# A change to a kernel

A Trainium2 kernel in Tile for eight cores. Each change is traced through the code before it is run; then its result is given, and at the end why.

## The reference

~~~python
import numpy as np
import jax
import jax.numpy as jnp
def _softmax(x, axis=-1):
    return jax.nn.softmax(x, axis=axis)
def _gelu(x):
    return jax.nn.gelu(x, approximate=True)
def _silu(x):
    return jax.nn.silu(x)
def _sigmoid(x):
    return jax.nn.sigmoid(x)
def _layernorm(x, axis=-1, eps=1e-5):
    m = jnp.mean(x, axis=axis, keepdims=True)
    v = jnp.var(x, axis=axis, keepdims=True)
    return (x - m) / jnp.sqrt(v + eps)
def _scatter_add(tgt, idx, src, axis=0):
    return tgt.at[idx].add(src)
def _segment_sum(src, seg, n):
    return jax.ops.segment_sum(src, seg, n)
kernel_name = 'mk_adj_preln_d2_adj_128_77babb'
def setup_float32(seed: int = 0):
    np.random.seed(seed)
    _w = jnp.asarray
    def _rec_inputs():
        import jax
        import jax.numpy as jnp
        _gk = jax.random.key(0)
        x = 7.22e-05 + 1 * jax.random.normal(jax.random.fold_in(_gk, 1), (8, 2048, 128), jnp.float32)
        _a = jax.random.bernoulli(jax.random.fold_in(_gk, 2), 0.0078125, (2048, 2048))
        _a = jnp.logical_or(_a, jnp.swapaxes(_a, -1, -2))
        _a = jnp.logical_or(_a, jnp.eye(2048, dtype=bool))
        _af = _a.astype(jnp.float32)
        _af = _af * jax.random.uniform(jax.random.fold_in(_gk, 3), (2048, 2048), jnp.float32, 0.05, 0.000976562)
        adj = _af
        return x, adj
    x, adj = _rec_inputs()
    def _L0_gnn_setup():
        import jax, jax.numpy as jnp
        import numpy as np
        B, N, F_IN, F_OUT, ORDERS = (32, 2048, 128, 128, 2)
        NUM_MATRICES = 2 * ORDERS + 1
        def _cheb_hops(x0, A, orders):
            hops = []
            x1 = jnp.einsum('bnf,nw->bwf', x0, A)
            hops.append(x1)
            xk_1, xk_2 = (x1, x0)
            for _ in range(2, orders + 1):
                x2 = 2.0 * jnp.einsum('bnf,nw->bwf', xk_1, A) - xk_2
                hops.append(x2)
                xk_1, xk_2 = (x2, xk_1)
            return hops
        key = jax.random.key(0)
        k1, k2, k3, k4, k5 = jax.random.split(key, 5)
        X = jax.random.normal(k1, (B, N, F_IN), dtype=jnp.float32)
        A1 = jax.random.uniform(k2, (N, N), dtype=jnp.float32) * (2.0 / N)
        A2 = jax.random.uniform(k3, (N, N), dtype=jnp.float32) * (2.0 / N)
        stdv = 1.0 / np.sqrt(F_OUT)
        Theta1 = jax.random.uniform(k4, (F_IN * NUM_MATRICES, F_OUT), dtype=jnp.float32, minval=-stdv, maxval=stdv)
        bias = jax.random.uniform(k5, (F_OUT,), dtype=jnp.float32, minval=-stdv, maxval=stdv)
        return {'X': X, 'A1': A1, 'A2': A2, 'Theta1': Theta1, 'bias': bias}
    _L0_gnn_all = _L0_gnn_setup()
    _L0_gnn_in = {k: v for k, v in _L0_gnn_all.items() if k in ('Theta1', 'bias', )}
    del _L0_gnn_all
    def _L1_gnn_setup():
        import jax, jax.numpy as jnp
        import numpy as np
        B, N, F_IN, F_OUT = (4, 4096, 128, 128)
        NEG_SLOPE = 0.2
        EDGE_PROB = 0.05
        key = jax.random.key(0)
        kx, ka, kw, ks, kd = jax.random.split(key, 5)
        x = jax.random.normal(kx, (B, N, F_IN), dtype=jnp.float32)
        a = (jax.random.uniform(ka, (N, N)) < EDGE_PROB).astype(jnp.float32)
        a = a.at[jnp.arange(N), jnp.arange(N)].set(1.0)
        bw = float(np.sqrt(6.0 / (F_IN + F_OUT)))
        w = jax.random.uniform(kw, (F_IN, F_OUT), minval=-bw, maxval=bw, dtype=jnp.float32)
        ba = float(np.sqrt(6.0 / (1 + F_OUT)))
        a_src = jax.random.uniform(ks, (F_OUT,), minval=-ba, maxval=ba, dtype=jnp.float32)
        a_dst = jax.random.uniform(kd, (F_OUT,), minval=-ba, maxval=ba, dtype=jnp.float32)
        return {'x': x, 'a': a, 'w': w, 'a_src': a_src, 'a_dst': a_dst}
    _L1_gnn_all = _L1_gnn_setup()
    _L1_gnn_in = {k: v for k, v in _L1_gnn_all.items() if k in ('w', 'a_src', 'a_dst', )}
    del _L1_gnn_all
    return {
        "x": x,
        "adj": adj,
        "L0_gnn_Theta1": _L0_gnn_in["Theta1"],
        "L0_gnn_bias": _L0_gnn_in["bias"],
        "L1_gnn_w": _L1_gnn_in["w"],
        "L1_gnn_a_src": _L1_gnn_in["a_src"],
        "L1_gnn_a_dst": _L1_gnn_in["a_dst"],
    }
def reference_float32(x, adj, L0_gnn_Theta1, L0_gnn_bias, L1_gnn_w, L1_gnn_a_src, L1_gnn_a_dst):
    import jax
    import jax.numpy as jnp
    def _L0_gnn_ref(X, A1, A2, Theta1, bias):
        import jax, jax.numpy as jnp
        import numpy as np
        B, N, F_IN, F_OUT, ORDERS = (32, 2048, 128, 128, 2)
        NUM_MATRICES = 2 * ORDERS + 1
        def _cheb_hops(x0, A, orders):
            hops = []
            x1 = jnp.einsum('bnf,nw->bwf', x0, A)
            hops.append(x1)
            xk_1, xk_2 = (x1, x0)
            for _ in range(2, orders + 1):
                x2 = 2.0 * jnp.einsum('bnf,nw->bwf', xk_1, A) - xk_2
                hops.append(x2)
                xk_1, xk_2 = (x2, xk_1)
            return hops
        xs = [X] + _cheb_hops(X, A1, ORDERS) + _cheb_hops(X, A2, ORDERS)
        x = jnp.stack(xs, axis=2)
        b, n = (X.shape[0], X.shape[1])
        x = x.reshape(b, n, -1)
        out = jax.nn.relu(x @ Theta1 + bias)
        return out
    def _L1_gnn_ref(x, a, w, a_src, a_dst):
        import jax, jax.numpy as jnp
        import numpy as np
        B, N, F_IN, F_OUT = (4, 4096, 128, 128)
        NEG_SLOPE = 0.2
        EDGE_PROB = 0.05
        h = jnp.einsum('bnf,fo->bno', x, w)
        e_src = jnp.einsum('bno,o->bn', h, a_src)
        e_dst = jnp.einsum('bno,o->bn', h, a_dst)
        e = jax.nn.leaky_relu(e_src[:, :, None] + e_dst[:, None, :], negative_slope=NEG_SLOPE)
        mask = (a > 0)[None, :, :]
        e = jnp.where(mask, e, -jnp.inf)
        alpha = jax.nn.softmax(e, axis=-1)
        out = jnp.einsum('bij,bjo->bio', alpha, h)
        return out
    h = jnp.maximum(_layernorm(x, axis=-1), 0.0)
    x = x + _L0_gnn_ref(h, adj, adj, L0_gnn_Theta1, L0_gnn_bias)
    h = jnp.maximum(_layernorm(x, axis=-1), 0.0)
    x = x + _L1_gnn_ref(h, adj, L1_gnn_w, L1_gnn_a_src, L1_gnn_a_dst)
    return x
_drawn_inputs = setup_float32
def setup_float32(seed=0):
    import zlib
    import numpy as np
    out = dict(_drawn_inputs(seed))
    spreads = {}
    factors = {}
    for name, (base, spread) in spreads.items():
        noise = np.random.default_rng([zlib.crc32(name.encode()), seed]).standard_normal(out[name].shape)
        drawn = base * np.exp(spread * noise) if base else spread * noise
        out[name] = jnp.asarray(drawn.astype(out[name].dtype))
    for name, factor in factors.items():
        out[name] = (out[name] * factor).astype(out[name].dtype)
    return out
def setup_inputs():
    return {k: jnp.asarray(v).astype(jnp.bfloat16) for k, v in setup_float32(0).items()}
def reference(**inputs):
    out = reference_float32(**{k: v.astype(jnp.float32) for k, v in inputs.items()})
    return jax.tree.map(lambda v: v.astype(jnp.bfloat16), out)
~~~

## The kernel

This version passes the check below.

~~~python
from concourse import mybir, bass, libnrt
A = mybir.AluOpType
AF = mybir.ActivationFunctionType
BF = mybir.dt.bfloat16
F32 = mybir.dt.float32
E = mybir.EngineType
BIG = -3e38
NEG = {(1, 0)}
NB = 16
EPS = 1e-5
SAFE = 13.0
def input_shard_spec():
    return {"x": (("core_a", "core_b", "hbm"), None, None)}
def route(arm, dst_rank):
    lg = arm.logical - arm.logical % 8 + dst_rank
    lg %= libnrt.TRN2_NUM_CORES_PER_NODE
    pd = libnrt.logical_to_physical_core_id(lg, arm.node_id_4, trn_type="TRN2")
    ps = arm.pa.phys
    pa = libnrt.PhysicalAddress.from_phys(pd)
    assert pd // 8 == ps // 8
    return pa, libnrt.get_dma_mask_from_physical(ps, pd)
def arrivals(arm, dst_rank):
    n = 0
    base = arm.logical - arm.logical % 8
    pd = libnrt.logical_to_physical_core_id((base + dst_rank) % 128, arm.node_id_4, trn_type="TRN2")
    for r in range(1, 8):
        ps = libnrt.logical_to_physical_core_id((base + r) % 128, arm.node_id_4, trn_type="TRN2")
        n += libnrt.get_dma_mask_from_physical(ps, pd).bit_count()
    return n
def kernel(tc, ins, outs):
    nc = tc.nc
    x, adj = ins["x"], ins["adj"]
    out = outs[0]
    pid = nc.partition_id()
    def rows(ap):
        return ap.rearrange("(c p t) f -> p c t f", c=4, t=4)
    evd = nc.dram_tensor("evd", [4, 8, 128, 512], BF)
    groups = [list(range(8))]
    with tc.sbuf_pool(name="sb", bufs=1) as sb, tc.sbuf_pool(name="wk", bufs=3) as wk, \
            tc.psum_pool(name="pp", bufs=2) as pp:
        xs = sb.tile([128, NB, 128], BF, name="xs")
        a2 = [sb.tile([128, 2, 2048], BF, name=f"a{k}") for k in range(NB // 2)]
        a = [a2[k // 2][:, k % 2, :] for k in range(NB)]
        th = sb.tile([128, 5, 128], BF, name="th")
        wext = sb.tile([128, 129], BF, name="wext")
        bias = sb.tile([128, 128], BF, name="bias")
        nc.vector.memset(bias[:], 0.0)
        zer = sb.tile([128, 512], BF, name="zer")
        nc.vector.memset(zer[:], 0.0)
        one0 = sb.tile([128, 128], BF, name="one0")
        nc.vector.memset(one0[:], 0.0)
        nc.vector.memset(one0[0:1, :], 1.0)
        asd = sb.tile([128, 2, 128], BF, name="asd")
        for c in range(4):
            nc.sync.dma_start(out=xs[:, 4 * c:4 * c + 4, :], in_=rows(x[0])[:, c])
        av = rows(adj)
        for k in range(NB):
            nc.sync.dma_start(out=a[k], in_=av[:, k // 4, k % 4])
            if k == 13:
                nc.sync.dma_start(out=th[:], in_=ins["L0_gnn_Theta1"].rearrange("(m f) o -> f m o", m=5))
        nc.sync.dma_start(out=wext[:, 0:128], in_=ins["L1_gnn_w"][:, :])
        nc.sync.dma_start(out=bias[0:1, :], in_=ins["L0_gnn_bias"].rearrange("(a f) -> a f", a=1))
        nc.sync.dma_start(out=asd[:, 0, :], in_=ins["L1_gnn_a_src"].rearrange("(a f) -> a f", a=1).to_broadcast([128, 128]))
        nc.sync.dma_start(out=asd[:, 1, :], in_=ins["L1_gnn_a_dst"].rearrange("(a f) -> a f", a=1).to_broadcast([128, 128]))
        own = sb.tile([128, 2048], BF, name="own")
        nc.sync.dma_start(out=own[:], in_=adj.rearrange("(s t) w -> s t w", t=4)[bass.ds((pid // 4 + 2) * 128, 128), bass.ds(pid % 4, 1), :]
                          .rearrange("s a w -> s (a w)"))
        idn = sb.tile([128, 128], BF, name="idn")
        nc.gpsimd.memset(idn[:], 0.0)
        nc.gpsimd.affine_select(out=idn[:], in_=idn[:], pattern=[[-1, 128]], compare_op=A.not_equal,
                                fill=1.0, base=0, channel_multiplier=1)
        mone = sb.tile([128, 1], F32, name="mone")
        nc.gpsimd.memset(mone[:], -1.0)
        epst = sb.tile([128, 1], F32, name="epst")
        nc.gpsimd.memset(epst[:], EPS)
        def layernorm(src, dst, nd):
            n = src.shape[1]
            st = wk.tile([128, 4, 6], F32, name="st")
            mv = wk.tile([128, 4, 2], F32, name="mv")
            for t in range(n):
                nc.vector.bn_stats(st[:, t, :], src[:, t, :])
                nc.vector.bn_aggr(mv[:, t, :], st[:, t, :])
            rs = wk.tile([128, 4], F32, name="rs")
            nc.scalar.activation(rs[:, 0:n], mv[:, 0:n, 1], AF.Ln, bias=epst[:])
            nc.scalar.activation(rs[:, 0:n], rs[:, 0:n], AF.Exp, scale=-0.5)
            if nd < n:
                nm = wk.tile([128, 4], F32, name="nm")
                nc.vector.scalar_tensor_tensor(nm[:, nd:n], mv[:, nd:n, 0], -1.0, rs[:, nd:n], A.mult, A.mult)
            if nd:
                tmp = wk.tile([128, 4, 128], BF, name="lnt", bufs=2)
                for t in range(nd):
                    nc.vector.tensor_scalar(tmp[:, t, :], src[:, t, :], mv[:, t, 0:1], rs[:, t:t + 1], A.subtract, A.mult)
                nc.vector.tensor_scalar(dst[:, 0:nd, :], tmp[:, 0:nd, :], 0.0, None, A.max)
            for t in range(nd, n):
                nc.scalar.activation(dst[:, t, :], src[:, t, :], AF.Relu, bias=nm[:, t:t + 1], scale=rs[:, t:t + 1])
        nc.scalar.preload_act_table_set("natural_log_exp_and_others")
        h0 = [sb.tile([128, 4, 128], BF, name=f"h0_{c}") for c in range(4)]
        h0T = [sb.tile([128, 8, 128], BF, name=f"h0T_{c}") for c in range(2)]
        with tc.manual_schedule(engines={mybir.EngineType.Activation}):
            for c in range(4):
                layernorm(xs[:, 4 * c:4 * c + 4, :], h0[c][:], 4 if c == 0 else 2)
        t24 = wk.tile([128, 128], F32, name="t24", bufs=1)
        nc.vector.tensor_tensor(t24[:], th[:, 2, :], th[:, 4, :], A.add)
        thA = sb.tile([128, 128], BF, name="thA")
        nc.vector.tensor_tensor(thA[:], th[:, 0, :], t24[:], A.subtract)
        thB = sb.tile([128, 128], BF, name="thB")
        nc.vector.tensor_tensor(thB[:], th[:, 1, :], th[:, 3, :], A.add)
        thC = sb.tile([128, 128], BF, name="thC")
        nc.vector.tensor_scalar(thC[:], t24[:], 2.0, None, A.mult)
        mA = [[sb.tile([128, 4, 512], BF, name=f"mA{jc}{ic}") for ic in range(2)] for jc in range(4)]
        mB = [sb.tile([128, 8, 512], BF, name=f"mB{jc}") for jc in range(4)]
        wv = [a[k].rearrange("p (c q t) -> p c t q", c=4, t=4) for k in range(NB)]
        wo = own[:].rearrange("p (c q t) -> p c t q", c=4, t=4)
        p1T = [sb.tile([128, 512], BF, name=f"p1T{c}") for c in range(4)]
        p1v = [p1T[c][:].rearrange("p (q t) -> p t q", t=4) for c in range(4)]
        with tc.psum_pool(name="p1", bufs=1) as p1:
            acc = [p1.tile([128, 512], F32, name=f"acc{q}") for q in range(4)]
            for w in range(10):
                nc.tensor.matmul(acc[w % 4][:], lhsT=zer[:, 0:128], rhs=zer[:], start=True, stop=True)
            for k in range(NB):
                for q in range(4):
                    nc.tensor.matmul(acc[q][:], lhsT=h0[k // 4][:, k % 4, :], rhs=a[k][:, 512 * q:512 * q + 512],
                                     start=(k == 0), stop=(k == NB - 1))
                if k < 8 and k % 2 == 1:
                    for jc in range(4):
                        pt = pp.tile([128, 4, 256], BF, name="pt")
                        for t in range(4):
                            for kk in range(2):
                                nc.tensor.transpose(pt[:, t, 128 * kk:128 * kk + 128], wv[k - 1 + kk][:, jc, t, :], idn[:])
                        i0 = 128 * ((k - 1) % 4)
                        neg = (jc, k // 4) in NEG
                        nc.vector.tensor_scalar(mA[jc][k // 4][:, :, i0:i0 + 256], pt[:], 0.0, BIG if neg else None,
                                                A.is_le if neg else A.is_gt, *([A.mult] if neg else []))
                if k in (9, 11):
                    h = (k - 9) // 2
                    pt = pp.tile([128, 8, 128], BF, name="pt")
                    for j in range(8):
                        nc.tensor.transpose(pt[:, j, :], h0[2 * h + j // 4][:, j % 4, :], idn[:])
                    nc.scalar.copy(h0T[h][:], pt[:])
            ms = tc.manual_schedule(engines={E.PE, E.DVE, E.Activation, E.Pool})
            ms.__enter__()
            evac = [nc.vector.tensor_copy, nc.scalar.copy]
            Z = h0
            pz = [None] * 4
            def zB(c):
                pz[c] = pp.tile([128, 4, 128], F32, name="pz") if c < 2 else p1.tile([128, 4, 128], F32, name=f"pz{c}", tag=f"acc{c - 2}")
                for t in range(4):
                    nc.tensor.matmul(pz[c][:, t, :], lhsT=h0T[c // 2][:, 4 * (c % 2) + t, :], rhs=thB[:], start=(t == 0), stop=False,
                                     skip_group_check=True)
            def zC(c):
                for t in range(4):
                    nc.tensor.matmul(pz[c][:, t, :], lhsT=p1v[c][:, t, :], rhs=thC[:], start=False, stop=True,
                                     skip_group_check=True)
                evac[c % 2](Z[c][:], pz[c][:])
            own_t = []
            def own_half(h):
                pt = pp.tile([128, 8, 128], BF, name="pt")
                for j in range(8):
                    nc.tensor.transpose(pt[:, j, :], wo[:, 2 * h + j // 4, j % 4, :], idn[:])
                own_t.append(pt)
            for q in range(4):
                evac[q % 2](p1T[q][:], acc[q][:])
            zB(0)
            zB(1)
            own_half(0)
            zC(0)
            zC(1)
            zB(2)
            zB(3)
            zC(2)
            zC(3)
        cc_cm = tc.collective(replica_groups=groups, shared_outs=[m[:] for m in mB] + [evd[:, :, :, :]], sems=8)
        cc = cc_cm.__enter__()
        mo = [sb.tile([128, 512], BF, name=f"mo{jc}") for jc in range(4)]
        def bcast(jc):
            nc.vector.tensor_scalar(mo[jc][:].rearrange("p (a b) -> p a b", a=4), own_t[jc // 2][:, 4 * (jc % 2):4 * (jc % 2) + 4, :], 0.0, None, A.is_gt)
            cc.remote_dma_broadcast_einops(mB[jc][:], mo[jc][:], remote_sem=cc.sems[jc], repeat="R p f -> S p R f")
        bcast(0)
        bcast(1)
        wa = sb.tile([128, 2], F32, name="wa")
        for q in range(2):
            tmp = wk.tile([128, 128], F32, name="wtmp", bufs=1)
            nc.vector.tensor_tensor(tmp[:], wext[:, 0:128], asd[:, q, :], A.mult)
            nc.vector.reduce_sum(wa[:, q:q + 1], tmp[:], axis=mybir.AxisListType.X)
        wsb = sb.tile([128, 128], BF, name="wsb")
        nc.vector.memset(wsb[:], 1.0)
        wsq = sb.tile([128, 4], BF, name="wsq")
        nc.vector.tensor_tensor(wsq[:, 0:2], wa[:], wa[:], A.mult)
        safe = sb.tile([128, 1], F32, name="safe")
        unsafe = sb.tile([128, 1], mybir.dt.int32, name="unsafe")
        flag = []
        def guard():
            pf = pp.tile([128, 2], F32, name="pf", tag="pt")
            nc.tensor.matmul(pf[:], lhsT=wsb[:], rhs=wsq[:, 0:2], start=True, stop=True)
            nc.vector.reduce_sum(safe[:], pf[:], axis=mybir.AxisListType.X)
            nc.vector.tensor_scalar(safe[:], safe[:], SAFE, None, A.is_le)
            nc.vector.tensor_scalar(unsafe[:], safe[:], -1.0, 1.0, A.mult, A.add)
            nc.vector.tensor_scalar(wa[:], wa[:], safe[:], None, A.mult)
            nc.vector.tensor_scalar(wext[:, 0:128], wext[:, 0:128], safe[:], None, A.mult)
            nc.vector.tensor_copy(wext[:, 128:129], wa[:, 1:2])
            nc.vector.tensor_scalar(wsb[:], wsb[:], wa[:, 0:1], None, A.mult)
            flag.append(nc.values_load(unsafe[0:1, 0:1], min_val=0, max_val=1))
        x1all = sb.tile([128, NB, 128], F32, name="x1")
        x1 = [x1all[:, 4 * c:4 * c + 4, :] for c in range(4)]
        hh = [sb.tile([128, 4, 129], BF, name=f"hh{c}") for c in range(4)]
        dq = [sb.tile([128, 4], F32, name=f"dq{c}") for c in range(4)]
        dv = [sb.tile([128, 4], F32, name=f"dv{c}") for c in range(4)]
        r = own[:].rearrange("p (a b) -> p a b", a=4)
        h2T = [p1T[c][:].rearrange("p (a b) -> p a b", a=4) for c in range(4)]
        pzs, lns, sd = {}, {}, {}
        def hop2(g, lo, hi):
            c, h = g // 2, g % 2
            if lo == 0:
                pzs[g] = pp.tile([128, 2, 128], F32, name="pz")
            for m in range(lo, hi):
                t, k = 2 * h + m // 18, m % 18
                o = pzs[g][:, m // 18, :]
                if k < NB:
                    nc.tensor.matmul(o, lhsT=wv[k][:, c, t, :], rhs=Z[k // 4][:, k % 4, :], start=(k == 0), stop=False)
                elif k == NB:
                    nc.tensor.matmul(o, lhsT=h0T[c // 2][:, 4 * (c % 2) + t, :], rhs=thA[:], start=False, stop=False)
                else:
                    nc.tensor.matmul(o, lhsT=one0[:], rhs=bias[:], start=False, stop=True)
        def xv(g):
            return x1[g // 2][:, 2 * (g % 2):2 * (g % 2) + 2, :]
        def post1(g):
            nc.vector.scalar_tensor_tensor(xv(g), pzs[g][:], 0.0, xs[:, 2 * g:2 * g + 2, :], A.max, A.add)
            st = wk.tile([128, 4, 6], F32, name="st")
            mv = wk.tile([128, 4, 2], F32, name="mv")
            for t in range(2):
                nc.vector.bn_stats(st[:, t, :], xv(g)[:, t, :])
            for t in range(2):
                nc.vector.bn_aggr(mv[:, t, :], st[:, t, :])
            rs = wk.tile([128, 4], F32, name="rs")
            lns[g] = mv, rs
        def post1b(g):
            mv, rs = lns[g]
            nc.scalar.activation(rs[:, 0:2], mv[:, 0:2, 1], AF.Ln, bias=epst[:])
            nc.scalar.activation(rs[:, 0:2], rs[:, 0:2], AF.Exp, scale=-0.5)
        def post2(g):
            mv, rs = lns[g]
            nm = wk.tile([128, 4], F32, name="nm")
            nc.vector.scalar_tensor_tensor(nm[:, 0:2], mv[:, 0:2, 0], -1.0, rs[:, 0:2], A.mult, A.mult)
            h2 = wk.tile([128, 2, 128], BF, name="h2", bufs=3)
            for t in range(2):
                nc.scalar.activation(h2[:, t, :], xv(g)[:, t, :], AF.Relu, bias=nm[:, t:t + 1], scale=rs[:, t:t + 1])
            lns[g] = h2
        def post3(g):
            c, h = g // 2, g % 2
            pt = pp.tile([128, 2, 128], BF, name="pt")
            for t in range(2):
                nc.tensor.transpose(pt[:, t, :], lns[g][:, t, :], idn[:])
            nc.scalar.copy(h2T[c][:, 2 * h:2 * h + 2, :], pt[:])
        def post4(g):
            c, h = g // 2, g % 2
            b = slice(2 * h, 2 * h + 2)
            ps = pp.tile([128, 258], F32, name="ps", tag="pt")
            for t in range(2):
                nc.tensor.matmul(ps[:, 256 + t:257 + t], lhsT=h2T[c][:, 2 * h + t, :], rhs=wext[:, 128:129], start=True, stop=True)
            nc.tensor.matmul(ps[:, 0:256], lhsT=wsb[:], rhs=h2T[c][:, b, :].rearrange("p a b -> p (a b)"), start=True, stop=True)
            ph = pp.tile([128, 2, 128], F32, name="ph", tag="pt")
            for t in range(2):
                nc.tensor.matmul(ph[:, t, :], lhsT=h2T[c][:, 2 * h + t, :], rhs=wext[:, 0:128], start=True, stop=True)
            nc.scalar.activation(dq[c][:, b], ps[:, 256:258], AF.Exp, scale=0.8)
            nc.scalar.activation(r[:, c, 256 * h:256 * h + 256], ps[:, 0:256], AF.Exp, scale=0.8)
            nc.scalar.activation(dv[c][:, b], ps[:, 256:258], AF.Exp, scale=0.2)
            sd[g] = ph
        def post5(g, act=False):
            c, h = g // 2, g % 2
            for t in range(2):
                o, v = hh[c][:, 2 * h + t, 0:128], dv[c][:, 2 * h + t:2 * h + t + 1]
                if act or t == 1:
                    nc.scalar.activation(o, sd[g][:, t, :], AF.Copy, scale=v)
                else:
                    nc.vector.tensor_scalar(o, sd[g][:, t, :], v, None, A.mult)
            nc.scalar.copy(hh[c][:, 2 * h:2 * h + 2, 128], dv[c][:, 2 * h:2 * h + 2])
        spare = []
        def mask(jc, j0, j1, ic):
            if ic < 2:
                return mA[jc][ic][:, j0:j1, :]
            return mB[jc][:, 4 * (ic - 2):4 * (ic - 2) + 4, 128 * j0:128 * j1].rearrange("p i (j b) -> p i j b", j=j1 - j0)
        def ts(jc, j0, j1, ics, b0=None, b1=None, h=None):
            nj, ni = j1 - j0, len(ics)
            if h is None:
                if spare:
                    tt = spare.pop().rearrange("p a b -> p (a b)")
                elif ni == 2:
                    tt = wk.tile([128, 4096], BF, name="tw", bufs=1)[:]
                else:
                    tt = wk.tile([128, 2048], BF, name="tt", bufs=4)[:]
                tt = tt[:, 0:nj * ni * 512]
                if ics[0] < 2:
                    tt = tt.rearrange("p (j n w) -> p j n w", j=nj, n=ni)
                else:
                    tt = tt.rearrange("p (i j b) -> p i j b", i=4 * ni, j=nj)
                h = {"tt": tt}
                for n, ic in enumerate(ics):
                    h[ic] = mask(jc, j0, j1, ic), tt[:, :, n, :] if ics[0] < 2 else tt[:, 4 * n:4 * n + 4]
            tt = h["tt"]
            rr = r[:, ics[0]:ics[-1] + 1, :].rearrange("p a b -> p (a b)")
            if ics[0] >= 2:
                rr = rr.rearrange("p (i b) -> p i b", b=128)
            for t in range(j0 if b0 is None else b0, j1 if b1 is None else b1):
                o = tt[:, t - j0].rearrange("p n w -> p (n w)") if ics[0] < 2 else tt[:, :, t - j0, :]
                nc.vector.tensor_scalar(o, rr, dq[jc][:, t:t + 1], 1.0, A.mult, A.max)
            return h
        zed = {}
        def zs(jc, ics, b0=0, b1=4, h=None):
            h = ts(jc, 0, 4, ics, 0, 0) if h is None else h
            for t in range(b0, b1):
                nc.scalar.activation(h["tt"][:, :, t, :], r[:, ics[0]:ics[-1] + 1, :].rearrange("p a (i b) -> p (a i) b", b=128),
                                     AF.Relu, scale=dq[jc][:, t:t + 1], bias=mone[:])
            for ic in ics:
                zed[jc, ic] = h[ic][1]
            return h
        def tm(h, ic, eng=None, b=None, z=False):
            m, w = h[ic]
            if b is not None:
                m, w = (m[:, b], w[:, b]) if ic < 2 else (m[:, :, b], w[:, :, b])
            (eng or nc.vector).tensor_tensor(w if z else m, m, w, A.mult)
        def acc_mask(h, ic):
            m, w = h[ic]
            nc.gpsimd.dma_start(out=w, in_=m, accum_op=A.add)
        def relu(h, ic, act=True):
            m, w = h[ic]
            if act:
                nc.scalar.activation(m, w, AF.Relu)
            else:
                nc.vector.tensor_scalar(m, w, 0.0, None, A.max)
        def P(jc, jb, ic, ib):
            if ic < 2:
                return mA[jc][ic][:, jb, 128 * ib:128 * ib + 128]
            return mB[jc][:, 4 * (ic - 2) + ib, 128 * jb:128 * jb + 128]
        pg = {}
        done = {}
        def gat(ic, jcs, p2):
            if ic not in pg:
                pool, tag = [(p2, "pg0"), (p2, "pg1"), (pp, "pz"), (pp, "pt")][ic]
                pg[ic] = [pool.tile([128, 2, 129], F32, name=f"pg{ic}_{h}", tag=tag) for h in range(2)]
                done[ic] = 0
            for jc in jcs:
                jc, z = jc if isinstance(jc, tuple) else (jc, False)
                done[ic] += 1
                for jb in range(4):
                    for t in range(4):
                        nc.tensor.matmul(pg[ic][t // 2][:, t % 2, :], lhsT=zed[jc, ic][:, t, jb, :] if z else P(jc, jb, ic, t),
                                         rhs=hh[jc][:, jb, :],
                                         start=(done[ic] == 1 and jb == 0 and t % 2 == 0),
                                         stop=(done[ic] == (4 if ic < 2 else 6) and jb == 3), skip_group_check=True)
        res = {}
        tmps = {}
        def fin1(ic):
            tmps[ic] = wk.tile([128, 4, 128], F32, name="fint", bufs=1)
            rc = wk.tile([128, 4], F32, name="rc")
            for h in range(2):
                nc.vector.reciprocal(rc[:, 2 * h:2 * h + 2], pg[ic][h][:, :, 128])
                for t in range(2):
                    b = 2 * h + t
                    nc.scalar.activation(tmps[ic][:, b, :], pg[ic][h][:, t, 0:128], AF.Copy, scale=rc[:, b:b + 1])
        def fin2(ic):
            res[ic] = wk.tile([128, 4, 128], BF, name="res", bufs=4)
            nc.vector.tensor_tensor(res[ic][:], tmps[ic][:], x1[ic][:], A.add)
        def fin(ic):
            res[ic] = wk.tile([128, 4, 128], BF, name="res", bufs=4)
            rc = wk.tile([128, 4], F32, name="rc")
            for h in range(2):
                nc.vector.reciprocal(rc[:, 2 * h:2 * h + 2], pg[ic][h][:, :, 128])
                for t in range(2):
                    b = 2 * h + t
                    nc.vector.scalar_tensor_tensor(res[ic][:, b, :], pg[ic][h][:, t, 0:128], rc[:, b:b + 1],
                                                   x1[ic][:, b, :], A.mult, A.add)
        def slow():
            wide = [a2[k][:].rearrange("p a b -> p (a b)") for k in range(NB // 2)]
            d, e, ng = [wide[k].bitcast(F32) for k in range(3)]
            hs = wide[3][:, 0:2048].rearrange("p (k f) -> p k f", f=128)
            ar = wide[3][:, 2048:4096]
            pe = wide[4][:, 0:2048]
            pT = wide[4][:, 2048:4096].rearrange("p (k f) -> p k f", f=128)
            w0 = wide[5][:, 0:128]
            wr = wide[5][:, 128:256]
            ones = wide[5][:, 256:384]
            ws = wide[5][:, 384:385]
            aa = wide[6][:, 0:256].rearrange("p (q f) -> p q f", q=2)
            v2 = wide[7].bitcast(F32)
            tmp, wv2, sc, mx = v2[:, 0:128], v2[:, 128:130], v2[:, 130:130 + NB], v2[:, 150:152]
            nc.sync.dma_start(out=w0, in_=ins["L1_gnn_w"][:, :])
            for q, n in enumerate(["L1_gnn_a_src", "L1_gnn_a_dst"]):
                nc.sync.dma_start(out=aa[:, q, :], in_=ins[n].rearrange("(a f) -> a f", a=1).to_broadcast([128, 128]))
                nc.vector.tensor_tensor(tmp, w0, aa[:, q, :], A.mult)
                nc.vector.reduce_sum(wv2[:, q:q + 1], tmp, axis=mybir.AxisListType.X)
            nc.vector.tensor_copy(ws, wv2[:, 0:1])
            nc.vector.memset(ones, 1.0)
            nc.vector.tensor_scalar(wr, ones, wv2[:, 1:2], None, A.mult)
            for c in range(4):
                p = pp.tile([128, 4, 128], F32, name="pd", tag="pt")
                nc.tensor.matmul(p[:].rearrange("p a b -> p (a b)"), lhsT=wr, rhs=h2T[c][:, :, :].rearrange("p a b -> p (a b)"), start=True, stop=True)
                nc.vector.tensor_copy(d.rearrange("p (c q t) -> p c t q", c=4, t=4)[:, c], p[:])
                p = pp.tile([128, 4, 128], F32, name="pd", tag="pt")
                for t in range(4):
                    nc.tensor.matmul(p[:, t, :], lhsT=h2T[c][:, t, :], rhs=w0, start=True, stop=True)
                nc.vector.tensor_copy(hs[:, 4 * c:4 * c + 4, :], p[:])
            pv = pe.rearrange("p (c q t) -> p c t q", c=4, t=4)
            p = pp.tile([128, NB], F32, name="pc", tag="pt")
            for k in range(NB):
                nc.tensor.matmul(p[:, k:k + 1], lhsT=h2T[k // 4][:, k % 4, :], rhs=ws, start=(k == 0), stop=True, skip_group_check=True)
            nc.vector.tensor_copy(sc[:, 0:NB], p[:])
            with tc.For_i(0, NB) as k:
                nc.sync.dma_start(out=ar, in_=adj.rearrange("(s t) w -> s t w", t=4)[bass.ds((k // 4) * 128, 128), bass.ds(k % 4, 1), :]
                                  .rearrange("s a w -> s (a w)"))
                nc.vector.tensor_scalar(e, d, sc[:, bass.ds(k, 1)], None, A.add)
                nc.vector.scalar_tensor_tensor(e, e, 0.2, e, A.mult, A.max)
                nc.vector.tensor_scalar(ng, ar, 0.0, -1e38, A.is_le, A.mult)
                nc.vector.tensor_tensor(e, e, ng, A.add)
                nc.vector.reduce_max(mx[:, 0:1], e, axis=mybir.AxisListType.X)
                nc.vector.tensor_scalar(mx[:, 0:1], mx[:, 0:1], -1.0, None, A.mult)
                nc.scalar.activation(pe, e, AF.Exp, bias=mx[:, 0:1])
                nc.vector.reduce_sum(mx[:, 1:2], pe, axis=mybir.AxisListType.X)
                nc.vector.reciprocal(mx[:, 1:2], mx[:, 1:2])
                for b in range(2):
                    p = pp.tile([128, 8, 128], BF, name="pq", tag="pt")
                    for j in range(8):
                        nc.tensor.transpose(p[:, j, :], pv[:, 2 * b + j // 4, j % 4, :], idn[:])
                    nc.vector.tensor_copy(pT[:, 8 * b:8 * b + 8, :], p[:])
                p = pp.tile([128, 128], F32, name="po", tag="pt")
                for j in range(NB):
                    nc.tensor.matmul(p[:], lhsT=pT[:, j, :], rhs=hs[:, j, :], start=(j == 0), stop=(j == NB - 1))
                xk = x1all[:, bass.ds(k, 1), :].rearrange("p a f -> p (a f)")
                nc.vector.scalar_tensor_tensor(xk, p[:], mx[:, 1:2], xk, A.mult, A.add)
        ov = out[:, :, :].rearrange("r (c p t) f -> c r p (t f)", c=4, t=4)
        def send(ic):
            src = res[ic][:].rearrange("p a b -> p (a b)")
            for arm in tc.SwitchCoreId([E.Pool], n=256):
                if arm.logical % 8:
                    pa, mask_ = route(arm, 0)
                    cc.remote_dma(evd[ic, arm.logical % 8], src, remote_sem=cc.sems[4 + ic], pid=pa.pnc, routing_id=pa.rid,
                                  dma_engine_mask=mask_)
                else:
                    cc.wait_inc(cc.sems[4 + ic], arrivals(arm, 0), acquire=[evd[ic, 1:8]])
            nc.sync.dma_start(out=ov[ic][0], in_=src, cond=pid == 0)
            nc.sync.dma_start(out=ov[ic][1:8], in_=evd[ic, 1:8], cond=pid == 0)
        with tc.psum_pool(name="p2", bufs=2) as p2:
            PL = nc.gpsimd
            hop2(0, 0, 18)
            own_half(1)
            bcast(2)
            bcast(3)
            hop2(0, 18, 30)
            guard()
            hop2(0, 30, 36)
            H = {}
            def tsq(key, jc, ics, j0, j1):
                for t in range(j0, j1):
                    def f(t=t):
                        H[key] = ts(jc, 0, 4, ics, t, t + 1, H.get(key))
                    yield f
            queue = [(.26, 1, f) for f in tsq("00", 0, [0], 0, 4)]
            queue += [(0, 1, lambda: tm(H["00"], 0, PL))]
            queue += [(.26, 2, f) for f in tsq("10", 1, [0], 0, 2)]
            queue += [(.26, 3, f) for f in tsq("11", 1, [1], 0, 4)]
            queue += [(0, 3, lambda: tm(H["11"], 1, PL))]
            queue += [(.26, 3, f) for f in tsq("10", 1, [0], 2, 4)]
            queue += [(0, 3, lambda: acc_mask(H["10"], 0))]
            queue += [(.26, 3, f) for f in tsq("01", 0, [1], 0, 4)]
            queue += [(0, 3, lambda: tm(H["01"], 1, PL))]
            queue += [(.4, 4, f) for f in tsq("2", 2, [0, 1], 0, 2)]
            queue += [(.6, 4, lambda: relu(H["10"], 0, False))]
            def work(budget, half):
                while queue and queue[0][1] <= half and budget >= queue[0][0] - .05:
                    c, _, f = queue.pop(0)
                    f()
                    budget -= c
            for g in range(7):
                post1(g)
                if g > 0:
                    work(.53, g - 2)
                    hop2(g + 1, 0, 10)
                    post3(g - 1)
                    post1b(g)
                    hop2(g + 1, 10, 20)
                    post4(g - 1)
                    post2(g)
                    work(.27, g - 2)
                    post5(g - 1)
                    hop2(g + 1, 20, 36)
                    if g < 6:
                        work(.53, g - 1)
                else:
                    post1b(g)
                    post2(g)
                    hop2(g + 1, 0, 36)
            post1(7)
            for jc in range(4):
                cc.wait_inc(cc.sems[jc], 16, acquire=[mB[jc][:]])
            post3(6)
            post1b(7)
            gat(0, [0], p2)
            post4(6)
            work(.4, 5)
            post2(7)
            spare.extend(a2[k][:] for k in range(NB // 2))
            gat(1, [1], p2)
            post3(7)
            gat(2, [0], p2)
            post4(7)
            post5(6, True)
            post5(7, True)
            work(9, 5)
            with tc.If(flag[0], preferred_fallthrough_block=True):
                slow()
            ts(2, 0, 4, [0, 1], 2, 4, H["2"])
            tm(H["2"], 1, PL)
            tm(H["2"], 0)
            gat(0, [1], p2)
            gat(1, [0], p2)
            gat(0, [2], p2)
            gat(2, [2], p2)
            T3 = ts(3, 0, 4, [0, 1])
            T0 = zs(0, [2, 3])
            tm(T3, 0)
            gat(0, [3], p2)
            tm(T3, 1)
            tm(T0, 2, PL, slice(0, 2), z=True)
            tm(T0, 2, PL, slice(2, 4), z=True)
            fin1(0)
            T1 = ts(1, 0, 4, [2, 3])
            gat(3, [0], p2)
            gat(1, [2, 3], p2)
            fin2(0)
            send(0)
            tm(T0, 3, PL, slice(0, 2), z=True)
            tm(T1, 2)
            T2 = zs(2, [2, 3], 0, 2)
            fin1(1)
            tm(T1, 3)
            gat(3, [2], p2)
            fin2(1)
            send(1)
            tm(T0, 3, PL, slice(2, 4), z=True)
            zs(2, [2, 3], 2, 4, T2)
            gat(2, [1, (0, True)], p2)
            gat(3, [1], p2)
            T4 = ts(3, 0, 4, [2, 3])
            tm(T4, 2)
            gat(2, [3], p2)
            gat(3, [(0, True)], p2)
            tm(T4, 3)
            gat(3, [3], p2)
            tm(T2, 2, z=True)
            gat(2, [(2, True)], p2)
            tm(T2, 3, z=True)
            gat(3, [(2, True)], p2)
            fin1(2)
            fin2(2)
            send(2)
            fin(3)
            send(3)
        ms.__exit__(None, None, None)
        cc_cm.__exit__(None, None, None)
~~~

## The check

Each version is built for the chip and then run in the instruction-level simulator with its race detector on. The run must end, and the outputs must be finite and agree with the reference within bounds. A version can fail by a data race, a semaphore race, a deadlock, NaN or inf, wrong values, a read of memory that it has not written, or a refusal by the build. The simulator fills memory that was never written with NaN and refuses most reads of bytes that still belong to an earlier tile. Tile gives a tile its slot at its first write; tiles of one tag take their slots in the order in which the code first writes them, while other ready work may be reordered; a deadlock over slots is found when the kernel is built.

## Change 1, to the kernel above

~~~diff
--- before.py
+++ after.py
@@ -169,7 +169,7 @@
             zB(3)
             zC(2)
             zC(3)
-        cc_cm = tc.collective(replica_groups=groups, shared_outs=[m[:] for m in mB] + [evd[:, :, :, :]], sems=8)
+        cc_cm = tc.collective(replica_groups=groups, shared_outs=[m[:] for m in mB] + [evd[:, :, :, :]], sems=9)
         cc = cc_cm.__enter__()
         mo = [sb.tile([128, 512], BF, name=f"mo{jc}") for jc in range(4)]
         def bcast(jc):
@@ -333,20 +333,22 @@
             return mB[jc][:, 4 * (ic - 2) + ib, 128 * jb:128 * jb + 128]
         pg = {}
         done = {}
-        def gat(ic, jcs, p2):
+        def gat(ic, jcs, p2, half=(0, 1)):
             if ic not in pg:
                 pool, tag = [(p2, "pg0"), (p2, "pg1"), (pp, "pz"), (pp, "pt")][ic]
                 pg[ic] = [pool.tile([128, 2, 129], F32, name=f"pg{ic}_{h}", tag=tag) for h in range(2)]
-                done[ic] = 0
+                done[ic] = [0, 0]
             for jc in jcs:
                 jc, z = jc if isinstance(jc, tuple) else (jc, False)
-                done[ic] += 1
+                for h in half:
+                    done[ic][h] += 1
                 for jb in range(4):
                     for t in range(4):
-                        nc.tensor.matmul(pg[ic][t // 2][:, t % 2, :], lhsT=zed[jc, ic][:, t, jb, :] if z else P(jc, jb, ic, t),
-                                         rhs=hh[jc][:, jb, :],
-                                         start=(done[ic] == 1 and jb == 0 and t % 2 == 0),
-                                         stop=(done[ic] == (4 if ic < 2 else 6) and jb == 3), skip_group_check=True)
+                        if t // 2 in half:
+                            n = done[ic][t // 2]
+                            nc.tensor.matmul(pg[ic][t // 2][:, t % 2, :], lhsT=zed[jc, ic][:, t, jb, :] if z else P(jc, jb, ic, t),
+                                             rhs=hh[jc][:, jb, :], start=(n == 1 and jb == 0 and t % 2 == 0),
+                                             stop=(n == (4 if ic < 2 else 6) and jb == 3), skip_group_check=True)
         res = {}
         tmps = {}
         def fin1(ic):
@@ -357,18 +359,6 @@
                 for t in range(2):
                     b = 2 * h + t
                     nc.scalar.activation(tmps[ic][:, b, :], pg[ic][h][:, t, 0:128], AF.Copy, scale=rc[:, b:b + 1])
-        def fin2(ic):
-            res[ic] = wk.tile([128, 4, 128], BF, name="res", bufs=4)
-            nc.vector.tensor_tensor(res[ic][:], tmps[ic][:], x1[ic][:], A.add)
-        def fin(ic):
-            res[ic] = wk.tile([128, 4, 128], BF, name="res", bufs=4)
-            rc = wk.tile([128, 4], F32, name="rc")
-            for h in range(2):
-                nc.vector.reciprocal(rc[:, 2 * h:2 * h + 2], pg[ic][h][:, :, 128])
-                for t in range(2):
-                    b = 2 * h + t
-                    nc.vector.scalar_tensor_tensor(res[ic][:, b, :], pg[ic][h][:, t, 0:128], rc[:, b:b + 1],
-                                                   x1[ic][:, b, :], A.mult, A.add)
         def slow():
             wide = [a2[k][:].rearrange("p a b -> p (a b)") for k in range(NB // 2)]
             d, e, ng = [wide[k].bitcast(F32) for k in range(3)]
@@ -426,18 +416,32 @@
                     nc.tensor.matmul(p[:], lhsT=pT[:, j, :], rhs=hs[:, j, :], start=(j == 0), stop=(j == NB - 1))
                 xk = x1all[:, bass.ds(k, 1), :].rearrange("p a f -> p (a f)")
                 nc.vector.scalar_tensor_tensor(xk, p[:], mx[:, 1:2], xk, A.mult, A.add)
+        def fin2(ic, eng=None):
+            res[ic] = wk.tile([128, 4, 128], BF, name="res", bufs=4)
+            (eng or nc.vector).tensor_tensor(res[ic][:], tmps[ic][:], x1[ic][:], A.add)
+        def fin(ic, h):
+            if ic not in res:
+                res[ic] = wk.tile([128, 4, 128], BF, name="res", bufs=4)
+            rc = wk.tile([128, 4], F32, name="rc")
+            nc.vector.reciprocal(rc[:, 0:2], pg[ic][h][:, :, 128])
+            for t in range(2):
+                b = 2 * h + t
+                nc.vector.scalar_tensor_tensor(res[ic][:, b, :], pg[ic][h][:, t, 0:128], rc[:, t:t + 1],
+                                               x1[ic][:, b, :], A.mult, A.add)
         ov = out[:, :, :].rearrange("r (c p t) f -> c r p (t f)", c=4, t=4)
-        def send(ic):
-            src = res[ic][:].rearrange("p a b -> p (a b)")
+        def send(ic, lo=0, hi=4, sem=None):
+            sem = cc.sems[4 + ic if sem is None else sem]
+            lo, hi = 128 * lo, 128 * hi
+            src = res[ic][:].rearrange("p a b -> p (a b)")[:, lo:hi]
             for arm in tc.SwitchCoreId([E.Pool], n=256):
                 if arm.logical % 8:
                     pa, mask_ = route(arm, 0)
-                    cc.remote_dma(evd[ic, arm.logical % 8], src, remote_sem=cc.sems[4 + ic], pid=pa.pnc, routing_id=pa.rid,
+                    cc.remote_dma(evd[ic, arm.logical % 8, :, lo:hi], src, remote_sem=sem, pid=pa.pnc, routing_id=pa.rid,
                                   dma_engine_mask=mask_)
                 else:
-                    cc.wait_inc(cc.sems[4 + ic], arrivals(arm, 0), acquire=[evd[ic, 1:8]])
-            nc.sync.dma_start(out=ov[ic][0], in_=src, cond=pid == 0)
-            nc.sync.dma_start(out=ov[ic][1:8], in_=evd[ic, 1:8], cond=pid == 0)
+                    cc.wait_inc(sem, arrivals(arm, 0), acquire=[evd[ic, 1:8, :, lo:hi]])
+            nc.sync.dma_start(out=ov[ic][0][:, lo:hi], in_=src, cond=pid == 0)
+            nc.sync.dma_start(out=ov[ic][1:8, :, lo:hi], in_=evd[ic, 1:8, :, lo:hi], cond=pid == 0)
         with tc.psum_pool(name="p2", bufs=2) as p2:
             PL = nc.gpsimd
             hop2(0, 0, 18)
@@ -527,32 +531,35 @@
             gat(1, [2, 3], p2)
             fin2(0)
             send(0)
-            tm(T0, 3, PL, slice(0, 2), z=True)
             tm(T1, 2)
             T2 = zs(2, [2, 3], 0, 2)
             fin1(1)
-            tm(T1, 3)
+            zs(2, [2, 3], 2, 4, T2)
             gat(3, [2], p2)
+            T4 = ts(3, 0, 4, [2, 3])
             fin2(1)
             send(1)
+            tm(T0, 3, PL, slice(0, 2), z=True)
             tm(T0, 3, PL, slice(2, 4), z=True)
-            zs(2, [2, 3], 2, 4, T2)
             gat(2, [1, (0, True)], p2)
-            gat(3, [1], p2)
-            T4 = ts(3, 0, 4, [2, 3])
             tm(T4, 2)
             gat(2, [3], p2)
-            gat(3, [(0, True)], p2)
+            tm(T2, 2, z=True)
+            gat(2, [(2, True)], p2)
+            tm(T1, 3)
+            fin1(2)
+            gat(3, [1, (0, True)], p2)
+            fin2(2, PL)
+            send(2)
             tm(T4, 3)
             gat(3, [3], p2)
-            tm(T2, 2, z=True)
-            gat(2, [(2, True)], p2)
-            tm(T2, 3, z=True)
-            gat(3, [(2, True)], p2)
-            fin1(2)
-            fin2(2)
-            send(2)
-            fin(3)
-            send(3)
+            tm(T2, 3, b=slice(0, 2), z=True)
+            gat(3, [(2, True)], p2, (0,))
+            tm(T2, 3, b=slice(2, 4), z=True)
+            gat(3, [(2, True)], p2, (1,))
+            fin(3, 0)
+            send(3, 0, 2)
+            fin(3, 1)
+            send(3, 2, 4, 8)
         ms.__exit__(None, None, None)
         cc_cm.__exit__(None, None, None)
~~~

### Trace

1. The diff, in order.
   - `sems=9`: one more collective semaphore.
   - `gat`: new argument `half`; `done[ic]` becomes a pair, one count per PSUM tile `pg[ic][h]`.
   - `fin2`: moved below `slow`, takes an engine. `fin`: split by half, with its own `rc`.
   - `send`: column range and semaphore index; `evd`, `res` and `ov` sliced by `lo:hi`.
   - Tail schedule: second half of `zs(2)`, `T4` and `tm(T0, 3)` moved; `tm(T1, 3)` later; `fin2(2, PL)`; `tm(T2, 3)` split by `b=slice(0, 2)` and `b=slice(2, 4)`, interleaved with `gat(3, ..., (0,))` and `(1,)`; `fin(3, h)` and two sends for block 3.

2. Semaphores. Sends 0, 1, 2 take `cc.sems[4]`, `[5]`, `[6]`. `send(3, 0, 2)` has `sem=None`, so index 7; `send(3, 2, 4, 8)` takes index 8. Nine semaphores give indices 0 to 8, and the broadcasts use 0 to 3. Each send has its own semaphore, waited on once with `arrivals(arm, 0)`, so no wait can be met by another send's increments.

3. Shapes in `send`. For `lo=0, hi=2` the columns are 0:256; for `lo=2, hi=4`, 256:512. `src` is `[128, 256]`, `evd[3, r, :, 0:256]` is `[128, 256]`, and `ov[3][1:8, :, 0:256]` matches `evd[3, 1:8, :, 0:256]`. The acquire covers the same region as the copy after it. The two halves of `res[3]` are disjoint, so `fin(3, 1)` can write while the first half is being sent. The bytes of `evd[3, 1:8]` are covered by the two pieces.

4. Counts in `gat`. For `ic=3` the jc entries are 0, 2, 1, (0,T), 3, (2,T). Five jc entries use the default `half=(0, 1)`, taking `done[3]` to `[5, 5]`; then `(0,)` gives `[6, 5]` and `(1,)` gives `[6, 6]`. Stop is at 6 with `jb == 3` for each tile. Start is at `n == 1`, `jb == 0`, `t % 2 == 0`, once in each of the two tiles. For `ic=2`: 0, 2, 1, (0,T), 3, (2,T) is also six; for `ic` 0 and 1, four. The group flags are right, with the first write in each tile clearing its bank as the Trainium skill's page on PSUM requires.

5. `fin` and `fin2`. `fin2(2, PL)` has `tmps[2]` and `x1[2]`, both F32 in SBUF, and `res[2]` in SBUF; GpSimd touches no PSUM here. `tmps` has `bufs=1`: `fin2(0)` precedes `fin1(1)`, `fin2(1)` precedes `fin1(2)`, and `fin2(2, PL)` closes the last. `res` has four buffers for four blocks; `if ic not in res` keeps one tile for both halves of block 3. In `fin`, `rc` is written as `[:, 0:2]` and read as `[:, t:t + 1]`, only columns just written.

6. Does the new queue order deadlock? Pool now runs `send(1)` before both `tm(T0, 3, PL, ...)`. Core 0 waits there for other cores' `send(1)`, which needs their `fin2(1)`; that needs `gat(1, [2, 3])`, issued earlier, and nothing from core 0's later work. On DVE `tm(T1, 3)` stands ahead of `fin1(2)`'s reciprocals, and on PE `gat(2, [(2, True)])`, which those reciprocals need, stands ahead of `gat(3, [1, ...])`. `tm(T2, 2)` stands ahead of that gather. No cycle appears.

7. Scratch tiles. T3, T0, T1, T2, T4 are still popped from `spare` in that order; each is 4 × 2 × 512 = 4096 elements, one `a2` pair. Moving `T4` earlier leaves T1's tile alone, so `tm(T1, 3)` still reads its own `w`. `zs(2, [2, 3], 2, 4, T2)` fills j blocks 2 and 3 of T2 before either `tm(T2, ...)`.

8. What does `tm(T2, 3, b=slice(0, 2), z=True)` cover? For `ic=3`, `mask` gives `mB[2][:, 4:8, 0:512]` viewed as `p i j b`, shape `[128, 4, 4, 128]`; `w` is `tt[:, 4:8]` of the `p (i j b) -> p i j b` view, same order. In `tm`, `ic >= 2` takes `(m[:, :, b], w[:, :, b])`. The slice therefore falls on dimension 2, which is j: j blocks 0 and 1 are masked, for all four i.

9. What does `gat(3, [(2, True)], p2, (0,))` read? `lhsT=zed[jc, ic][:, t, jb, :]` with `zed[2, 3] = h[3][1]`, the same view. `t` indexes i, `jb` indexes j. `if t // 2 in half` with half 0 keeps t = 0, 1, while `for jb in range(4)` still runs through 0, 1, 2, 3.
   - jb = 0, t = 0: `[:, 0, 0, :]`, masked.
   - jb = 1, t = 1: `[:, 1, 1, :]`, masked.
   - jb = 2, t = 0: `[:, 0, 2, :]`, j block 2, not yet masked.
   - jb = 3, t = 1: `[:, 1, 3, :]`, not yet masked.

10. Could the later `tm(T2, 3, b=slice(2, 4), z=True)` be ordered before those reads? It follows the gather in the code, so the dependency it forms is write-after-read: the multiply waits for the matmuls. The manual schedule keeps PE and DVE order as well. The four matmuls with jb 2, 3 and t 0, 1 thus read the raw output of `zs`, that is `relu(r * dq - 1)` without adjacency. Every such access is ordered and every byte was written, so this is neither a race nor an unwritten read. The second gather, half 1, runs after both multiplies and is correct.

11. Size of the error. The intended contribution is mask plus mask times z. For block `ic=3`, i groups 0 and 1 (256 output rows per core), 256 source nodes (j blocks 2 and 3 of jc 2) contribute z whether or not an edge exists. The adjacency has about 1.6 % entries, roughly 32 edges per row over all 2048 nodes, so some 4 real edges stand among these 256. The scores e have a spread of order one, so z is positive for a large share of the pairs and of order one. The spurious weight exceeds the true total. Column 128 of `hh` puts the same weights in the denominator, so the result stays finite but becomes an average over mostly unrelated nodes. The attention term of those rows changes by a sizeable part of itself; the residual `x1` softens this but bf16 rounding is far smaller. The exact bound of the comparison is not printed.

12. Weighing. Semaphores, slices, counts, slots and queue order close. The one fault is certain on every schedule: `tm` splits by j while `gat` splits by i. The forecast is finite, wrong values in a quarter-core-block of rows; the only road to a pass is a loose bound.

Verdict before the run: it gives wrong values (chance of passing: 10 in 100).

### Result

The version gave wrong values.

~~~text
AssertionError: relative error 2.101343e-02 > 2e-2
assert 0.02101342641188158 < 0.02
~~~

## Trying a fix

Steps 8 to 10 found it: `b=slice(0, 2)` masks j blocks, while gather `(0,)` reads i groups 0 and 1 over every j, giving 2.101343e-02 against 2e-2. The two split multiplies need i slices matching `t // 2`; whole-block `T0` masking may keep j.

~~~diff
--- before.py
+++ after.py
@@ -314,6 +314,8 @@
                 zed[jc, ic] = h[ic][1]
             return h
-        def tm(h, ic, eng=None, b=None, z=False):
+        def tm(h, ic, eng=None, b=None, z=False, i=None):
             m, w = h[ic]
+            if i is not None:
+                m, w = m[:, i], w[:, i]
             if b is not None:
                 m, w = (m[:, b], w[:, b]) if ic < 2 else (m[:, :, b], w[:, :, b])
@@ -554,7 +556,7 @@
             tm(T4, 3)
             gat(3, [3], p2)
-            tm(T2, 3, b=slice(0, 2), z=True)
+            tm(T2, 3, z=True, i=slice(0, 2))
             gat(3, [(2, True)], p2, (0,))
-            tm(T2, 3, b=slice(2, 4), z=True)
+            tm(T2, 3, z=True, i=slice(2, 4))
             gat(3, [(2, True)], p2, (1,))
             fin(3, 0)
~~~

The first multiply now masks i groups 0 and 1 over all j, exactly what the first gather reads; the second does the same for 2 and 3. Together they cover the block once. Shapes become `[128, 2, 4, 128]`, with no new tile or count. The remaining risk is a fault hidden behind the value error, such as a race around the split sends, or another source of error; the trace's semaphore and slice checks make both unlikely. Chance of passing: 94 in 100.

The patched version passed the check.

The patched version passes, which fits the split axis as the whole fault: each half of the multiply now fills exactly the i groups that the next gather reads. It was not run on a chip. The patch cures the fault, adds no wait beyond the true dependencies and keeps the interleaving of `tm(T2, 3, ...)` with the two gathers. The code shows no other split multiply whose gather comes between its halves.

## Why change 1 failed

The deciding rule, from the code, is that every slice a gather reads must be masked before it. Order alone does not supply this: the late multiply waited for the reads, so the check saw only wrong values. The split of `tm(T0, 3, ...)` along j does no harm, because both of its halves stand ahead of the gather that reads them.

The kernel before the change was protected by one whole `tm(T2, 3, z=True)` ahead of the gather. A chip executing the same ordered instructions would also add unmasked weights (not run).

The trace in hindsight. Step 9, with steps 8 and 10, decided it and named the true cause. False: step 6, "Core 0 waits there for other cores' `send(1)`": by default `cc.wait_inc` executes nothing and holds no engine; later accesses to the acquired `evd` slices wait, here the `nc.sync` copy. Its conclusion of no cycle stands. False: step 12, "a quarter-core-block of rows": 256 of 2048 rows is an eighth of a core's rows. Step 11's "The spurious weight exceeds the true total" is an estimate from assumed score spreads, and neither the message nor the passing run settles it. The open bound is settled: 2e-2, exceeded only narrowly. The counts in steps 2, 4 and 7 recount correctly.

To carry over. When a masking step and the matmuls that consume it are both split in halves, write out which axis each slice cuts and check that every slice a consumer reads was finished by the producer steps that stand ahead of it.
